# A change to a kernel

A Trainium2 kernel in raw Bass. Each change is traced through the code before it is run; then its result is given, and at the end why.

## The inputs

From the reference program:

~~~python
kernel_name = 'mk_cond_seq_d2_seqx_r8_16bda9'
~~~

The reference program's inputs, by name, type and shape:

~~~text
x: float32 [4, 256, 256]
cond_2048: float32 [4, 256]
pos_BxS: int32 [4, 256]
mask_1x1xSxS_ff0: float32 [1, 1, 256, 256]
mask_Bx1xSxS_bf1: bool [4, 1, 256, 256]
L0_cond_Wqkv: float32 [768, 256]
L0_cond_q_bias: float32 [256]
L0_cond_v_bias: float32 [256]
L0_cond_scale_mul_log: float32 [1, 16, 1, 1]
L0_cond_Wproj: float32 [256, 256]
L0_cond_bproj: float32 [256]
L0_cond_Wada: float32 [1536, 256]
L0_cond_bada: float32 [1536]
L0_cond_Wfc1: float32 [1024, 256]
L0_cond_bfc1: float32 [1024]
L0_cond_Wfc2: float32 [256, 1024]
L0_cond_bfc2: float32 [256]
L1_cond_norm_w: float32 [256, 256]
L1_cond_qkv_w: float32 [768, 256]
L1_cond_scale: float32 [4]
L1_cond_out_w: float32 [256, 256]
~~~

## The kernel

This version passes the check below. Parts that the changes do not touch are left out, as marked.

~~~python
from contextlib import ExitStack
import numpy as np
import concourse.bass as bass
from concourse import mybir
F32 = mybir.dt.float32
F32R = mybir.dt.float32r
BF16 = mybir.dt.bfloat16
I32 = mybir.dt.int32
ALU = mybir.AluOpType
ACT = mybir.ActivationFunctionType
AX = mybir.AxisListType
P = 128
B, L, C = 4, 256, 256
NT = B * L // P
TB = L // P
FC = C // P
H0, D0 = 16, C // 16
PAIRS = H0 // 2
SLOT = 64
H1, D1 = 4, C // 4
HID = 4 * C
HC = HID // P
# ... lines 23 to 27 left out
RING = 3
# ... lines 29 to 37 stand in the diff
    kind, b = stage.rstrip("0123456789"), stage[-1]
# ... lines 39 to 47 stand in the diff
        return [((w, t, u), "act") for t in tiles for w in ("qT", "kT") for u in range(2)]
    if kind in ("M", "MX", "X"):
# ... lines 50 to 63 left out
        return [(("aT", b), "dve"), (("pj", b), "dve")]
# ... lines 65 to 71 stand in the diff
        return [(("xT", 2, b), "act")] + [(("qk1", t), "act") for t in tiles] + [(("v1", b), "act")]
    if kind == "Rb":
        return [((w, t), "act") for t in tiles for w in ("q1T", "k1T0", "k1T1")]
    if kind in ("N", "NY", "Y"):
# ... lines 76 to 89 left out
        self.number, self.emptied = {}, {}
# ... lines 91 to 97 left out
        self.keys = list(self.number)
def positions(order, kinds):
    out = {}
    for stage in order:
        kind = stage.rstrip("0123456789")
        if kind in kinds:
            out[(kinds.index(kind), int(stage[-1]))] = len(out)
    return out
# ... lines 106 to 112 stand in the diff
        def sem(name):
            return ctx.enter_context(nc.semaphore(name))
        xs = sb("xs", [P, NT, C])
        x2 = sb("x2", [P, NT, C])
        wqkv_hi, wqkv_lo = (sb(n, [P, FC, 3 * C], F32R) for n in ("wqkv_hi", "wqkv_lo"))
        wp_hi, wp_lo = (sb(n, [P, FC, C], F32R) for n in ("wp_hi", "wp_lo"))
        wo_hi, wo_lo = (sb(n, [P, FC, C], F32R) for n in ("wo_hi", "wo_lo"))
# ... lines 120 to 126 stand in the diff
        ps = sb("ps", [P, 4, 2, TB, L])
# ... lines 128 to 132 left out
        o_raw = sb("o_raw", [P, 2, 2 * L])
        o_tok = sb("o_tok", [P, TB, C])
        at_hi, at_lo = (sb(n, [P, FC, L], F32R) for n in ("at_hi", "at_lo"))
        row = sb("row", [P, R_END])
        col = sb("col", [P, 24])
        rope_sb = sb("rope_sb", [P, TB, 2, D1 // 2])
        bias_sb = sb("bias_sb", [P, TB, L])
# ... lines 140 to 143 left out
        sel = sb("sel", [P, H1, P], F32R)
        silu = sb("silu", [P, 3, FC * B])
# ... lines 146 to 153 stand in the diff
        rstd = sb("rstd", [P, 3, B, TB])
# ... lines 155 to 160 stand in the diff
        sh1 = sb("sh1", [P, TB, 2 * H1])
# ... lines 162 to 164 left out
        cnt = sb("cnt", [P, 1])
        flag = sb("flag", [1, 1], I32)
        term = stage_a[:, 2048:2048 + C]
        wnorm_sb = gam[:, 0, :].rearrange("p (f n) -> p f n", f=FC)
        mask_u8 = o_tok[:, :, :].rearrange("p t n -> p (t n)").bitcast(mybir.dt.uint8)\
            .rearrange("p (b t k) -> p b t k", b=B, t=TB)
        sel_f = o_raw[:, 1, :].rearrange("p (h n) -> p h n", h=H1)
        srep = ps[:, 0].rearrange("p a b n -> p (a b n)").rearrange("p (c n) -> p c n", n=P)
# ... lines 173 to 180 stand in the diff
        w2_lo = kstk[:, 1, 8:16, :]
        gelu_u = ps[:, 0].rearrange("p a b n -> p (a b n)").rearrange("p (s n) -> p s n", s=2)
# ... lines 183 to 189 stand in the diff
        ring = ctx.enter_context(nc.psum_tensor("ring", [P, RING, 512], F32))
        pv = ctx.enter_context(nc.psum_tensor("pv", [P, 512], F32))
        s_col, s_row, s_bias, s_mask, s_rope, s_norm, s_wada, s_wq, s_wp, s_w1, s_w2, s_wq1, s_wo = (
            sem(f"in_{n}") for n in ("col", "row", "bias", "mask", "rope", "norm", "wada", "wq", "wp",
                                     "w1", "w2", "wq1", "wo"))
        s_x = [sem(f"in_x{b}") for b in range(B)]
        mask_ready = sem("mask_ready")
        kzero_ready = sem("k_stack_zeros_ready")
        const_ready = sem("const_ready")
        ring_full = sem("ring_full")
        ring_dve, ring_act = sem("ring_emptied_by_vector"), sem("ring_emptied_by_scalar")
        silu_exp, silu_ready, srep_ready = sem("silu_exp"), sem("silu_ready"), sem("srep_ready")
        sml_min = sem("scale_mul_log_clamped")
        mod_ready = sem("mod_ready")
        scales_ready = sem("scales_ready")
        flag_ready = sem("flag_ready")
        w_hi, w_lo_d, w_lo_p = sem("weights_hi"), sem("weights_lo_vector"), sem("weights_lo_pool")
        xb_ready = sem("x_bias_ready")
# ... lines 208 to 221 stand in the diff
        sq_u, z_ready, t_ready, h_ready, h_hi_ready, h_lo_ready = (
            sem(n) for n in ("gelu_square", "gelu_poly", "gelu_tanh", "gelu_out", "h_hi_ready",
                             "h_lo_ready"))
        s_out = sem("out_stored")
        dve_step, pool_step = sem("vector_step"), sem("pool_step")
        block = ctx.enter_context(nc.Block())
        def full(key):
            return ring_full, ring_plan.number[key] + 1
        def emptied(key):
            engine, value = ring_plan.emptied[key]
            return (ring_dve if engine == "dve" else ring_act), value
        def bank(key):
            return ring[:, ring_plan.number[key] % RING, :]
# ... lines 235 to 237 left out
        def stepper(eng, s):
            count = [0]
            def step(ins):
                count[0] += 1
                ins.then_inc(s, 1)
                eng.wait_ge(s, count[0])
# ... lines 244 to 250 stand in the diff
            def load_x(b):
                sp.dma_start(xs[:, TB * b:TB * b + TB, :], x_v[:, TB * b:TB * b + TB, :])\
# ... lines 253 to 273 stand in the diff
            sp.wait_ge(w_lo_d, 2)
            sp.dma_start(stage_b[:, :].rearrange("p (f n) -> p f n", f=HC),
                         wfc2.rearrange("(f p) n -> p f n", p=P)).then_inc(s_w2, 16)
# ... lines 277 to 299 left out
        def _(pool):
# ... lines 301 to 305 left out
            step(g.memset(ident[:, :], 0.0))
            step(g.affine_select(out=ident[:, :], in_=ident[:, :], compare_op=ALU.not_equal, fill=1.0, base=0,
# ... lines 308 to 315 stand in the diff
            g.memset(shs1[:, :].bitcast(F32), 0.0)
            for j in range(2):
                step(g.affine_select(out=sel_f, in_=sel_f, compare_op=ALU.not_equal,
                                     fill=1.0, base=-H1 * j, pattern=[[-1, H1], [0, P]],
                                     channel_multiplier=1))
            g.tensor_copy(sel[:, :, :], sel_f).then_inc(const_ready, 1)
            def rstd_of(kind, b):
# ... lines 323 to 328 stand in the diff
                if kind == "G":
                    pool.wait_ge(s_mask, 16)
                    g.tensor_scalar(mask_add[:, :, :, :], mask_u8, -1.0, -NEG, ALU.add, ALU.mult)\
                     .then_inc(mask_ready, 1)
                if kind == "Pa":
                    rstd_of(0, b)
                    for t in range(TB * b, TB * b + TB):
                        pool.wait_ge(*emptied(("qk", t)))
                        if t >= TB:
                            pool.wait_ge(stk_hi, t - TB + 1)
# ... lines 339 to 353 stand in the diff
                    pool.wait_ge(xh_ready, norm_no[(0, b)] + 1)
# ... lines 355 to 369 left out
                if kind == "Wb":
# ... lines 371 to 377 left out
                    g.tensor_tensor(wo_lo[:, :, :], stage_b[:, 0:FC * C].rearrange("p (f n) -> p f n", f=FC),
                                    wo_hi[:, :, :], ALU.subtract).then_inc(w_lo_p, 1)
                if kind == "F":
# ... lines 381 to 390 stand in the diff
                    for t in range(TB * b, TB * b + TB):
                        pool.wait_ge(*emptied(("qk1", t)))
                        if t >= TB:
                            pool.wait_ge(stk1_hi, t - TB + 1)
# ... lines 395 to 408 stand in the diff
                            pool.wait_ge(w_hi, 5)
                            pool.wait_ge(w_lo_p, 3)
                        if t >= TB:
                            pool.wait_ge(rope_done, t - TB + 1)
# ... lines 413 to 421 left out
        def _(act):
            a = nc.scalar
            def split_hi(s, amount, dst, src):
                act.wait_ge(s, amount)
                a.activation(dst, src, ACT.Copy).then_inc(w_hi, 1)
            def modulate(kind, b):
                key = ("xT", kind, b)
                n = norm_no[(kind, b)]
# ... lines 430 to 435 stand in the diff
                for f in range(FC):
                    if kind == 2:
                        ins = a.activation(xmt[:, f, :], src[:, f, :], ACT.Identity, bias=0.0,
                                           scale=mod[:, 8 + f, b:b + 1])
                    else:
                        ins = a.activation(xmt[:, f, :], src[:, f, :], ACT.Identity,
                                           bias=mod[:, 4 + 2 * kind + f, b:b + 1],
                                           scale=mod[:, 2 * kind + f, b:b + 1])
                ins.then_inc(ring_act, 1)
# ... lines 445 to 469 left out
            for stage in ORDER:
# ... lines 471 to 499 left out
                if kind == "Pb":
                    for t in range(TB * b, TB * b + TB):
# ... lines 502 to 508 stand in the diff
                        a.activation(s[:, H0:2 * H0, 32:48], q[:, H0:2 * H0], ACT.Copy).then_inc(stk_hi, 1)
                    for t in range(TB * b, TB * b + TB):
                        tok = slice((t % TB) * P, (t % TB) * P + P)
# ... lines 512 to 544 left out
                if kind == "F":
# ... lines 546 to 559 left out
                    def gelu_mid(j):
                        n = (HC // 2) * b + j
                        act.wait_ge(z_ready, n + 1)
                        a.activation(gelu_z[:, n % 2, :], gelu_z[:, n % 2, :], ACT.Tanh, scale=GELU_C * GELU_A)\
# ... lines 564 to 577 stand in the diff
                        a.activation(s[:, H1:2 * H1, D1:2 * D1], r[:, H1:2 * H1], ACT.Copy).then_inc(stk1_hi, 1)
                    for t in range(TB * b, TB * b + TB):
                        tok = slice((t % TB) * P, (t % TB) * P + P)
# ... lines 581 to 611 left out
        def _(pe):
            mm = nc.tensor.matmul
            bias_flag = [None]
            def claim(key):
                before = previous_in_bank(key)
                if before is not None:
                    pe.wait_ge(*emptied(before))
                return bank(key)
            def three(dst, lhs, rhs, start, stop):
                mm(dst, lhs[0], rhs[0], start=start, stop=False)
                mm(dst, lhs[0], rhs[1], start=False, stop=False)
                return mm(dst, lhs[1], rhs[0], start=False, stop=stop)
# ... lines 624 to 629 stand in the diff
                dst = claim(key)
                pe.wait_ge(xh_ready, norm_no[(kind, b)] + 1)
                transposes(dst, [xh[:, t, f * P:(f + 1) * P] for f in range(FC) for t in range(TB)])\
                    .then_inc(ring_full, 1)
# ... lines 634 to 725 left out
            def project(b, names, w, source):
# ... lines 727 to 732 left out
                for i in range(TB):
                    tok = slice(i * P, i * P + P)
                    for f in range(FC):
                        last = three(dst[:, i * C:(i + 1) * C], (at_hi[:, f, tok], at_lo[:, f, tok]),
                                     (w[0][:, f, :], w[1][:, f, :]), f == 0, f == FC - 1)
                last.then_inc(ring_full, 1)
            for stage in ORDER:
                kind, b = stage.rstrip("0123456789"), stage[-1]
# ... lines 741 to 754 stand in the diff
                                      col[:, f * B:(f + 1) * B], start=(f == 0), stop=(f == FC - 1))
                    last.then_inc(ring_full, 1)
# ... lines 757 to 763 stand in the diff
                        for f in range(FC):
                            last = mm(dst, srep[:, f * B + i, :], wada_sb[:, f, 0:2 * C], start=(f == 0), stop=(f == FC - 1))
                        last.then_inc(ring_full, 1)
# ... lines 767 to 771 left out
                if kind == "Pb":
                    if b == 0:
                        pe.wait_ge(const_ready, 2)
# ... lines 775 to 781 stand in the diff
                                transposes(dst, [flat[:, base + (4 * u + i) * P:base + (4 * u + i + 1) * P]
                                                 for i in range(4)]).then_inc(ring_full, 1)
# ... lines 784 to 797 left out
                if kind == "F":
# ... lines 799 to 801 left out
                    for j in range(HC // 2):
                        dst = claim(("f1", b, j))
                        for i in range(2):
                            c = slice((2 * j + i) * P, (2 * j + i + 1) * P)
                            for f in range(FC):
# ... lines 807 to 812 stand in the diff
                    dst = claim(("f2", b))
                    pe.wait_ge(h_lo_ready, (HC // 2) * (b + 1))
# ... lines 815 to 821 stand in the diff
                    norm_transposed(2, b)
# ... lines 823 to 825 left out
                if kind == "Rb":
                    for t in range(TB * b, TB * b + TB):
                        pe.wait_ge(stk1_hi, t + 1)
# ... lines 829 to 835 stand in the diff
                    if y is not None:
# ... lines 837 to 875 left out
                    if y is not None:
# ... lines 877 to 897 left out
                        transposes(dst, [o_raw[:, 1, i * P:(i + 1) * P] for i in range(4)]).then_inc(ring_full, 1)
# ... lines 899 to 901 left out
# ... lines 902 to 907 stand in the diff
                for i in range(TB):
                    step(v.bn_aggr(mv[:, kind, b, i, :], bnst[:, kind, b, i, :]))
                if kind < 2:
                    v.tensor_scalar(ve[:, kind, b, :], mv[:, kind, b, :, 1], LN_EPS, None, ALU.add).then_inc(stats_ready, 1)
# ... lines 912 to 915 left out
            def normalise(kind, b, src):
                n = norm_no[(kind, b)]
                dve.wait_ge(rstd_ready, stat_no[(kind, b)] + 1)
                if n >= 1:
                    dve.wait_ge(*full(("xT",) + norm_at[n - 1]))
                for i in range(TB):
                    mean = mv[:, kind, b, i, 0:1] if kind < 2 else zero_col[:, :]
                    ins = v.tensor_scalar(xh[:, i, :], src[:, TB * b + i, :], mean, rstd[:, kind, b, i:i + 1],
                                          ALU.subtract, ALU.mult)
                ins.then_inc(xh_ready, 1)
            def split_norm(kind, b):
                n = norm_no[(kind, b)]
                dve.wait_ge(*emptied(("xT", kind, b)))
                if n >= 2:
                    dve.wait_ge(*full(last_matmul_of_norm(*norm_at[n - 2])))
                step(v.tensor_copy(xm_hi[:, n % 2], xmt[:, :, :]))
                v.tensor_tensor(xm_lo[:, n % 2], xmt[:, :, :], xm_hi[:, n % 2], ALU.subtract).then_inc(xm_ready, 1)
# ... lines 933 to 975 left out
            def split_attention(key, n):
                dve.wait_ge(at_hi_ready, n + 1)
                v.tensor_tensor(at_lo[:, :, :], bank(key).rearrange("p (f n) -> p f n", f=FC), at_hi[:, :, :],
                                ALU.subtract).then_inc(ring_dve, 1)
            for stage in ORDER:
                kind, b = stage.rstrip("0123456789"), stage[-1]
# ... lines 982 to 992 stand in the diff
                    v.tensor_tensor(silu[:, 2, :], silu[:, 0, :], col[:, 0:FC * B], ALU.mult).then_inc(silu_ready, 1)
                    dve.wait_ge(silu_ready, 1)
                    v.tensor_copy(srep, silu[:, 2, :].unsqueeze(2).to_broadcast([P, FC * B, P]))\
# ... lines 996 to 1013 stand in the diff
                        dve.wait_ge(w_hi, n + 1)
# ... lines 1015 to 1020 stand in the diff
                         .then_inc(ring_dve, 1)
                if kind == "Pa":
# ... lines 1023 to 1033 left out
                    if b == 0:
                        dve.wait_ge(const_ready, 3)
                    for i in range(TB):
                        ins = v.tensor_tensor(vs[:, b % 3, i, :, 0:D0],
# ... lines 1038 to 1061 stand in the diff
                         .then_inc(stk_lo, 1)
# ... lines 1063 to 1080 left out
                if kind == "F":
# ... lines 1082 to 1088 left out
                    def gelu_out(j):
                        n = (HC // 2) * b + j
                        dve.wait_ge(t_ready, n + 1)
# ... lines 1092 to 1103 stand in the diff
                if kind == "E":
                    dve.wait_ge(*full(("f2", b)))
# ... lines 1106 to 1108 left out
                    v.scalar_tensor_tensor(x2[:, batch, :], bank(("f2", b)).rearrange("p (t n) -> p t n", t=TB), 0.5,
                                           gam2, ALU.mult, ALU.mult).then_inc(ring_dve, 1)
                    dve.wait_ge(*emptied(("f2", b)))
                    v.tensor_tensor(xs[:, batch, :], x2[:, batch, :], xs[:, batch, :], ALU.add).then_inc(x3_ready, 1)
                    dve.wait_ge(x3_ready, b + 1)
                    statistics(2, b, xs)
# ... lines 1115 to 1128 stand in the diff
                        bb = rope_b[:, t % 2, :].rearrange("p (g d) -> p g d", d=D1 // 2)
                        if t == 0:
                            dve.wait_ge(s_rope, 16)
# ... lines 1132 to 1137 left out
                        b4 = rope_b[:, t % 2, :].rearrange("p (h s d) -> p h s d", s=2, d=D1 // 2)
# ... lines 1139 to 1152 stand in the diff
                            ins = v.tensor_tensor(sr[:, 2 * H1:3 * H1, i * D1:(i + 1) * D1], r[:, H1:2 * H1],
                                                  s[:, H1:2 * H1, 0:D1], ALU.subtract)
                        ins.then_inc(stk1_lo, 1)
# ... lines 1156 to 1213 left out
    rows = np.concatenate([arr(L0_cond_q_bias), np.zeros(C, np.float32), arr(L0_cond_v_bias), arr(L0_cond_bproj),
                           arr(L0_cond_bfc2), arr(L0_cond_bada)[:2 * C], arr(L0_cond_scale_mul_log).reshape(-1),
                           arr(L1_cond_scale)])[None, :]
# ... lines 1217 to 1219 left out
    rope = np.stack([np.cos(theta), np.sin(theta)], axis=1).astype(np.float32)
# ... lines 1221 to 1237 left out
~~~

## The check

Each version is built for the chip and then run in the instruction-level simulator with its race detector on. The run must end, and the outputs must be finite and agree with the reference within bounds. A version can fail by a data race, a semaphore race, a deadlock, NaN or inf, wrong values, a read of memory that it has not written, or a refusal by the build. The simulator fills memory that was never written with NaN and refuses most reads of bytes that still belong to an earlier tile.

## Change 1, to the kernel above

~~~diff
--- before.py
+++ after.py
@@ -29,9 +29,9 @@
 R_QK, R_V, R_PF, R_GAM, R_SML, R_SC = 0, 512, 768, 1280, 1792, 1808
 R_END = 1812
 ORDER = ["A", "Wq", "Pa0", "G", "Pb0", "Pa1", "M0", "Pb1", "Pa2", "MX10", "Pb2", "J0", "Pa3", "MX21",
-         "Pb3", "J1", "MX32", "Wa", "J2", "X3", "Wb", "T0", "J3", "F0", "T1", "E0", "F1", "T2",
-         "E1", "F2", "T3", "E2", "F3", "Ra0", "E3", "Rb0", "Ra1", "N0", "Rb1", "Ra2",
-         "NY10", "Rb2", "O0", "Ra3", "NY21", "Rb3", "O1", "NY32", "O2", "Y3", "O3"]
+         "Pb3", "J1", "MX32", "Wa", "J2", "X3", "Wb", "T0", "J3", "F0", "F1", "E0", "F2", "E1", "F3",
+         "E2", "Ra0", "E3", "Rb0", "Ra1", "N0", "Rb1", "Ra2", "NY10", "Rb2", "O0", "Ra3", "NY21",
+         "Rb3", "O1", "NY32", "O2", "Y3", "O3"]
 def mx_units(m):
     return [(("mx", m, i // PAIRS, i % PAIRS), "dve") for i in range(TB * PAIRS)]
 def units_of(stage):
@@ -39,9 +39,9 @@
     b = int(b) if b.isdigit() else None
     tiles = [TB * b + i for i in range(TB)] if b is not None else []
     if kind == "A":
-        return [(("ada",), "dve"), (("flag",), "dve")]
+        return [(("ada",), "dve")]
     if kind == "G":
-        return [(("gam", i), "dve") for i in range(B)]
+        return [(("ada2",), "dve"), (("flag",), "dve")] + [(("gam", i), "dve") for i in range(B)]
     if kind == "Pa":
         return [(("xT", 0, b), "act")] + [(("qk", t), "dve") for t in tiles] + [(("v", b), "dve")]
     if kind == "Pb":
@@ -65,7 +65,8 @@
     if kind == "T":
         return [(("xT", 1, b), "act")]
     if kind == "F":
-        return [(("f1", b, j), "act") for j in range(HC // 2)]
+        out = [(("f1", b, j), "act") for j in range(HC // 2)]
+        return out[:1] + [(("xT", 1, b + 1), "act")] + out[1:] if b < B - 1 else out
     if kind == "E":
         return [(("f2", b), "dve")]
     if kind == "Ra":
@@ -106,7 +107,8 @@
 def build(nc, x, wqkv, wproj, wada, wfc1, wfc2, wnorm, wqkv1, wout1, cols, rows, rope, bias, mask, out):
     ring_plan = Ring(ORDER)
     stat_no = positions(ORDER, ["Pa", "J", "E"])
-    norm_no = positions(ORDER, ["Pa", "T", "Ra"])
+    norm_keys = [key[1:] for key in ring_plan.keys if key[0] == "xT"]
+    norm_no = {key: n for n, key in enumerate(norm_keys)}
     with ExitStack() as ctx:
         def sb(name, shape, dt=F32):
             return ctx.enter_context(nc.sbuf_tensor(name, shape, dt))
@@ -120,7 +122,7 @@
         stage_a = sb("stage_a", [P, FC * 6 * C])
         stage_b = sb("stage_b", [P, 2048])
         gam = sb("gam", [P, B, 2 * C])
-        stack = sb("stack", [P, TB, 2 * H0, SLOT])
+        stack = sb("stack", [P, TB, 2 * H0, SLOT], F32R)
         qstk = sb("qstk", [P, 2, PAIRS, L], F32R)
         kstk = sb("kstk", [P, 2, H0, L], F32R)
         vs = sb("vs", [P, 3, TB, H0, 32])
@@ -146,8 +148,8 @@
         mod = sb("mod", [P, 10, B])
         sm = sb("sm", [P, H0])
         sqs = sb("sqs", [P, 2 * H1])
-        half_neg = sb("half_neg", [P, 2 * H0])
-        half_pos = sb("half_pos", [P, 2 * H1])
+        half_neg = sb("half_neg", [P, TB])
+        half_pos = sb("half_pos", [P, H1])
         bnst = sb("bnst", [P, 3, B, TB, 6])
         mv = sb("mv", [P, 3, B, TB, 2])
         ve = sb("ve", [P, 3, B, TB])
@@ -155,6 +157,7 @@
         zero_col = sb("zero_col", [P, 1])
         ss = sb("ss", [P, TB, 2 * H0])
         rn = sb("rn", [P, TB, 2 * H0])
+        nt = sb("nt", [P, TB, 2 * H0])
         nm = sb("nm", [P, TB, 2, PAIRS])
         shp = sb("shp", [P, TB, 2, 2 * PAIRS])
         shs = sb("shs", [2 * 2 * PAIRS, L])
@@ -173,8 +176,9 @@
         wada_sb = stage_a[:, :].rearrange("p (f n) -> p f n", f=FC)
         rope_a = stage_a[:, 0:1024].rearrange("p (t n) -> p t n", t=2)
         rope_b = stage_a[:, 1024:2048].rearrange("p (t n) -> p t n", t=2)
-        h_hi = qstk[:, 0]
-        h_lo = qstk[:, 1]
+        stack_flat = stack[:, :, :, :].rearrange("p t h s -> p t (h s)")
+        h_hi = (qstk[:, 0], stack_flat[:, 0].rearrange("p (c n) -> p c n", c=HC))
+        h_lo = (qstk[:, 1], stack_flat[:, 1].rearrange("p (c n) -> p c n", c=HC))
         w1_hi = kstk[:, 0, 0:8, :].rearrange("p a b -> p (a b)").rearrange("p (f n) -> p f n", f=FC)
         w1_lo = kstk[:, 0, 8:16, :].rearrange("p a b -> p (a b)").rearrange("p (f n) -> p f n", f=FC)
         w2_hi = kstk[:, 1, 0:8, :]
@@ -183,7 +187,7 @@
         gelu_z = ps[:, 1].rearrange("p a b n -> p (a b n)").rearrange("p (s n) -> p s n", s=2)
         k1 = kstk[:, 0, :, :].rearrange("p (s w h) n -> p s w h n", s=2, w=2)
         q1 = kstk[:, 1, 0:8, :].rearrange("p (s h) n -> p s h n", s=2)
-        stk1 = stack[:, :, :, :].rearrange("p t h s -> p t (h s)")[:, :, 0:12 * P]\
+        stk1 = stack_flat[:, :, 0:12 * P]\
             .rearrange("p t (g n) -> p t g n", g=12)
         v1 = vs[:, :, :, :, :].rearrange("p s t h d -> p s t (h d)")[:, :, :, 0:C]
         psx = ctx.enter_context(nc.psum_tensor("psx", [P, 2, 2, TB, L], F32))
@@ -208,14 +212,14 @@
         x2_ready, x2b_ready, x3_ready = sem("x2_ready"), sem("x2_bias_ready"), sem("x3_ready")
         stats_ready, rstd_ready = sem("stats_ready"), sem("rstd_ready")
         xh_ready, xmt_ready, xm_ready = sem("xh_ready"), sem("xmt_ready"), sem("xm_ready")
-        sq_ready, ss_ready, rn_ready = sem("sq_ready"), sem("ss_ready"), sem("rn_ready")
+        sq_ready, seed_ready, rn_ready = sem("sq_ready"), sem("seed_ready"), sem("rn_ready")
         qn_ready, stk_hi, stk_lo = sem("qn_ready"), sem("stack_hi"), sem("stack_lo")
         stk_hi_first, stk1_hi_first = sem("stack_hi_first"), sem("stack1_hi_first")
         nm_ready, shp_ready, shift_in = sem("negmax_ready"), sem("shift_ready"), sem("shift_in")
         s_full, exp_done = sem("scores_full"), sem("exp_done")
         pv_full, pv_taken = sem("pv_full"), sem("pv_taken")
         at_hi_ready, at_ready = sem("at_hi_ready"), sem("at_ready")
-        sq1_ready, ss1_ready, rn1_ready = sem("sq1_ready"), sem("ss1_ready"), sem("rn1_ready")
+        sq1_ready, seed1_ready, rn1_ready = sem("sq1_ready"), sem("seed1_ready"), sem("rn1_ready")
         cos_done, rope_done = sem("cos_done"), sem("rope_done")
         stk1_hi, stk1_lo = sem("stack1_hi"), sem("stack1_lo")
         sh1_ready = sem("shift1_ready")
@@ -244,7 +248,7 @@
             return step
         def last_matmul_of_norm(kind, b):
             return [("v", b), ("f1", b, HC // 2 - 1), ("v1", b)][kind]
-        norm_at = {n: key for key, n in norm_no.items()}
+        norm_at = norm_keys
         @block.sync
         def _(sp):
             x_v = x.rearrange("(t p) c -> p t c", p=P)
@@ -253,21 +257,28 @@
                   .then_inc(s_x[b], 16)
             sp.dma_start(col[:, :], cols).then_inc(s_col, 16)
             load_x(0)
-            sp.dma_start(wada_sb, wada.rearrange("(f p) n -> p f n", p=P)).then_inc(s_wada, 16)
+            wada_v = wada.rearrange("(f p) n -> p f n", p=P)
+            def load_wada(a, b_):
+                sp.dma_start(wada_sb[:, :, a:b_], wada_v[:, :, a:b_]).then_inc(s_wada, 16)
+            load_wada(2 * C, 3 * C)
+            load_wada(4 * C, 5 * C)
             sp.dma_start(stage_b[:, 0:FC * 3 * C].rearrange("p (f n) -> p f n", f=FC),
                          wqkv.rearrange("(f p) n -> p f n", p=P)).then_inc(s_wq, 16)
-            sp.dma_start(row[:, :], rows.to_broadcast([P, R_END]))\
-              .then_inc(s_row, 16)
+            sp.dma_start(row[:, :], rows.to_broadcast([P, R_END])).then_inc(s_row, 16)
+            load_wada(3 * C, 4 * C)
+            load_wada(5 * C, 6 * C)
+            load_wada(0, 2 * C)
+            sp.dma_start(wnorm_sb, wnorm.rearrange("(f p) n -> p f n", p=P)).then_inc(s_norm, 16)
+            load_x(1)
             sp.dma_start(stage_b[:, FC * 3 * C:FC * 4 * C].rearrange("p (f n) -> p f n", f=FC),
                          wproj.rearrange("(f p) n -> p f n", p=P)).then_inc(s_wp, 16)
-            for b in range(1, B):
-                load_x(b)
-            sp.dma_start(wnorm_sb, wnorm.rearrange("(f p) n -> p f n", p=P)).then_inc(s_norm, 16)
+            load_x(2)
+            load_x(3)
             sp.dma_start(bias_sb[:, :, :], bias.rearrange("(t p) k -> p t k", p=P)).then_inc(s_bias, 16)
             sp.dma_start(rope_sb[:, :, :, :], rope.rearrange("(t p) s d -> p t s d", p=P)).then_inc(s_rope, 16)
             sp.dma_start(mask_u8, mask.rearrange("b (t p) k -> p b t k", p=P)).then_inc(s_mask, 16)
             sp.wait_ge(*emptied(("gam", B - 1)))
-            sp.wait_ge(*emptied(("ada",)))
+            sp.wait_ge(*emptied(("ada2",)))
             sp.dma_start(stage_a[:, 0:FC * HID].rearrange("p (f n) -> p f n", f=FC),
                          wfc1.rearrange("(f p) n -> p f n", p=P)).then_inc(s_w1, 16)
             sp.wait_ge(w_hi, 2)
@@ -308,8 +319,8 @@
                                  pattern=[[-1, P]], channel_multiplier=1))
             g.tensor_copy(ident_b[:, :], ident[:, :])
             g.memset(ones[:, :], 1.0).then_inc(const_ready, 1)
-            step(g.memset(stack[:, :, :, 48:64], 0.0))
-            g.memset(stack[:, :, H0:2 * H0, 48:50], 1.0).then_inc(const_ready, 1)
+            step(g.memset(stack[:, :, :, 48:64].bitcast(F32), 0.0))
+            g.memset(stack[:, :, H0:2 * H0, 48:50].bitcast(F32), 1.0).then_inc(const_ready, 1)
             step(g.memset(vs[:, :, :, :, 16:32], 0.0))
             g.memset(vs[:, :, :, :, 16:17], 1.0).then_inc(const_ready, 1)
             step(g.memset(sel_f, 0.0))
@@ -323,6 +334,14 @@
                 pool.wait_ge(stats_ready, stat_no[(kind, b)] + 1)
                 g.tensor_tensor(rstd[:, kind, b, :], ve[:, kind, b, :], half_neg[:, 0:TB], ALU.pow)\
                  .then_inc(rstd_ready, 1)
+            def inverse_root(seeded, b, n):
+                pool.wait_ge(seeded, b + 1)
+                y, x_, t = rn[:, :, 0:n], ss[:, :, 0:n], nt[:, :, 0:n]
+                for _ in range(3):
+                    step(g.tensor_tensor(t, x_, y, ALU.mult))
+                    step(g.tensor_tensor(t, t, y, ALU.mult))
+                    step(g.tensor_scalar(t, t, -0.5, 1.5, ALU.mult, ALU.add))
+                    step(g.tensor_tensor(y, y, t, ALU.mult))
             for stage in ORDER:
                 kind, b = stage.rstrip("0123456789"), stage[-1]
                 b = int(b) if b.isdigit() else None
@@ -339,15 +358,11 @@
                             pool.wait_ge(stk_lo, t - TB + 1)
                         g.tensor_tensor(qn[:, t % TB, :], qk[:, t % TB, :], qk[:, t % TB, :], ALU.mult)\
                          .then_inc(sq_ready, 1)
-                    for t in range(TB * b, TB * b + TB):
-                        pool.wait_ge(ss_ready, t + 1)
-                        if t >= TB:
-                            pool.wait_ge(qn_ready, t - TB + 1)
-                        step(g.tensor_tensor(rn[:, t % TB, :], ss[:, t % TB, :], half_neg[:, :], ALU.pow))
-                        if t == 0:
-                            pool.wait_ge(scales_ready, 1)
-                        g.tensor_tensor(rn[:, t % TB, 0:H0], rn[:, t % TB, 0:H0], sm[:, :], ALU.mult)\
-                         .then_inc(rn_ready, 1)
+                    inverse_root(seed_ready, b, 2 * H0)
+                    if b == 0:
+                        pool.wait_ge(scales_ready, 1)
+                    g.tensor_tensor(rn[:, :, 0:H0], rn[:, :, 0:H0], sm[:, :].unsqueeze(1).to_broadcast([P, TB, H0]),
+                                    ALU.mult).then_inc(rn_ready, 1)
                 if kind == "J":
                     tiles = slice(TB * b, TB * b + TB)
                     pool.wait_ge(*emptied(("gam", b)))
@@ -381,10 +396,8 @@
                     for j in range(HC // 2):
                         n = (HC // 2) * b + j
                         pool.wait_ge(h_hi_ready, n + 1)
-                        if b >= 1:
-                            pool.wait_ge(*full(("f2", b - 1)))
-                        g.tensor_tensor(h_lo[:, 2 * j:2 * j + 2, :], gelu_u[:, n % 2, :].rearrange("p (a n) -> p a n", a=2),
-                                        h_hi[:, 2 * j:2 * j + 2, :], ALU.subtract).then_inc(h_lo_ready, 1)
+                        g.tensor_tensor(h_lo[b % 2][:, 2 * j:2 * j + 2, :], gelu_u[:, n % 2, :].rearrange("p (a n) -> p a n", a=2),
+                                        h_hi[b % 2][:, 2 * j:2 * j + 2, :], ALU.subtract).then_inc(h_lo_ready, 1)
                 if kind == "E":
                     rstd_of(2, b)
                 if kind == "Ra":
@@ -395,14 +408,9 @@
                             pool.wait_ge(stk1_lo, t - TB + 1)
                         g.tensor_tensor(qn[:, t % TB, :], qk[:, t % TB, :], qk[:, t % TB, :], ALU.mult)\
                          .then_inc(sq1_ready, 1)
-                    for t in range(TB * b, TB * b + TB):
-                        pool.wait_ge(ss1_ready, t + 1)
-                        if t >= TB:
-                            pool.wait_ge(rope_done, t - TB + 1)
-                        step(g.tensor_tensor(rn[:, t % TB, 0:2 * H1], ss[:, t % TB, 0:2 * H1],
-                                             half_neg[:, 0:2 * H1], ALU.pow))
-                        g.tensor_tensor(rn[:, t % TB, 0:2 * H1], rn[:, t % TB, 0:2 * H1], sqs[:, :], ALU.mult)\
-                         .then_inc(rn1_ready, 1)
+                    inverse_root(seed1_ready, b, 2 * H1)
+                    g.tensor_tensor(rn[:, :, 0:2 * H1], rn[:, :, 0:2 * H1],
+                                    sqs[:, :].unsqueeze(1).to_broadcast([P, TB, 2 * H1]), ALU.mult).then_inc(rn1_ready, 1)
                     for t in range(TB * b, TB * b + TB):
                         if t == 0:
                             pool.wait_ge(s_rope, 16)
@@ -430,6 +438,8 @@
                 act.wait_ge(*full(key))
                 if n == 0:
                     act.wait_ge(mod_ready, 1)
+                if kind == 1 and b == 0:
+                    act.wait_ge(mod_ready, 2)
                 if n >= 1:
                     act.wait_ge(xm_ready, n)
                 src = bank(key).rearrange("p (f n) -> p f n", f=FC)
@@ -502,7 +512,7 @@
                         act.wait_ge(qn_ready, t + 1)
                         if t >= TB:
                             act.wait_ge(*full(("kT", t - TB, 1)))
-                        s = stack[:, t % TB].bitcast(F32R)
+                        s = stack[:, t % TB]
                         q = qn[:, t % TB, :].rearrange("p (h d) -> p h d", d=D0)
                         a.activation(s[:, :, 0:16], q, ACT.Copy).then_inc(stk_hi_first, 1)
                         a.activation(s[:, 0:H0, 16:32], q[:, 0:H0], ACT.Copy)
@@ -564,14 +574,16 @@
                          .then_inc(t_ready, 1)
                     for j in range(HC // 2):
                         gelu_in(j)
+                        if j == 0 and b < B - 1:
+                            modulate(1, b + 1)
                         if j >= 1:
                             gelu_mid(j - 1)
                     gelu_mid(HC // 2 - 1)
                 if kind == "Rb":
                     for t in range(TB * b, TB * b + TB):
                         act.wait_ge(rope_done, t + 1)
-                        act.wait_ge(*full(("k1T1", t - TB) if t >= TB else ("kT", NT - 1, 1)))
-                        s = stk1[:, t % TB].bitcast(F32R)
+                        act.wait_ge(*full(("k1T1", t - TB) if t >= TB else ("f2", B - 1)))
+                        s = stk1[:, t % TB]
                         r = qn[:, t % TB, :].rearrange("p (h d) -> p h d", d=D1)
                         a.activation(s[:, 0:H1, 0:D1], r[:, 0:H1], ACT.Copy)
                         a.activation(s[:, H1:2 * H1, 0:D1], r[:, H1:2 * H1], ACT.Copy).then_inc(stk1_hi_first, 1)
@@ -624,6 +636,12 @@
             def transposes(dst, sources, idt=None):
                 for i, src in enumerate(sources):
                     last = nc.tensor.transpose(dst[:, i * P:(i + 1) * P], src, ident[:, :])
+                return last
+            def adaptive(dst, chunks):
+                for j in chunks:
+                    for f in range(FC):
+                        last = mm(dst[:, B * j:B * j + B], wada_sb[:, f, 2 * C + j * P:2 * C + (j + 1) * P],
+                                  silu[:, 2, f * B:(f + 1) * B], start=(f == 0), stop=(f == FC - 1))
                 return last
             def norm_transposed(kind, b):
                 key = ("xT", kind, b)
@@ -741,14 +759,14 @@
                 b = int(b) if b.isdigit() else None
                 if kind == "A":
                     pe.wait_ge(const_ready, 1)
-                    pe.wait_ge(s_wada, 16)
+                    pe.wait_ge(s_wada, 32)
+                    pe.wait_ge(silu_ready, 1)
+                    adaptive(claim(("ada",)), (0, 1, 4, 5)).then_inc(ring_full, 1)
+                if kind == "G":
+                    pe.wait_ge(s_wada, 80)
                     pe.wait_ge(s_norm, 16)
-                    pe.wait_ge(silu_ready, 1)
-                    dst = claim(("ada",))
-                    for j in range(8):
-                        for f in range(FC):
-                            mm(dst[:, B * j:B * j + B], wada_sb[:, f, 2 * C + j * P:2 * C + (j + 1) * P],
-                               silu[:, 2, f * B:(f + 1) * B], start=(f == 0), stop=(f == FC - 1))
+                    dst = claim(("ada2",))
+                    adaptive(dst, (2, 3, 6, 7))
                     for j in range(FC):
                         for f in range(FC):
                             last = mm(dst[:, B * (8 + j):B * (9 + j)], wnorm_sb[:, f, j * P:(j + 1) * P],
@@ -757,7 +775,6 @@
                     dst = claim(("flag",))
                     pe.wait_ge(flag_ready, 1)
                     mm(dst[0:1, 0:1], cnt[:, :], ones[:, 0:1], start=True, stop=True).then_inc(ring_full, 1)
-                if kind == "G":
                     pe.wait_ge(srep_ready, 1)
                     for i in range(B):
                         dst = claim(("gam", i))
@@ -775,7 +792,7 @@
                     for t in range(TB * b, TB * b + TB):
                         pe.wait_ge(stk_hi, t + 1)
                         pe.wait_ge(stk_lo, t + 1)
-                        flat = stack[:, t % TB].rearrange("p h s -> p (h s)")
+                        flat = stack_flat[:, t % TB].bitcast(F32)
                         for w, base in (("qT", 0), ("kT", H0 * SLOT)):
                             for u in range(2):
                                 dst = claim((w, t, u))
@@ -807,6 +824,8 @@
                                 last = three(dst[:, i * L:(i + 1) * L], (w1_hi[:, f, c], w1_lo[:, f, c]),
                                              operand(1, b, f, slice(0, L)), f == 0, f == FC - 1)
                         last.then_inc(ring_full, 1)
+                        if j == 0 and b < B - 1:
+                            norm_transposed(1, b + 1)
                 if kind == "E":
                     if b == 0:
                         pe.wait_ge(w_lo_p, 2)
@@ -815,7 +834,7 @@
                     for i in range(TB):
                         tok = slice(i * P, i * P + P)
                         for c in range(HC):
-                            last = three(dst[:, i * C:(i + 1) * C], (h_hi[:, c, tok], h_lo[:, c, tok]),
+                            last = three(dst[:, i * C:(i + 1) * C], (h_hi[b % 2][:, c, tok], h_lo[b % 2][:, c, tok]),
                                          (w2_hi[:, c, :], w2_lo[:, c, :]), c == 0, c == HC - 1)
                     last.then_inc(ring_full, 1)
                 if kind == "Ra":
@@ -829,7 +848,7 @@
                         pe.wait_ge(stk1_lo, t + 1)
                         for i, w in enumerate(("q1T", "k1T0", "k1T1")):
                             dst = claim((w, t))
-                            transposes(dst, [stk1[:, t % TB, 4 * i + h, :] for h in range(H1)]).then_inc(ring_full, 1)
+                            transposes(dst, [stk1[:, t % TB, 4 * i + h, :].bitcast(F32) for h in range(H1)]).then_inc(ring_full, 1)
                 if kind in ("N", "NY", "Y"):
                     m = int(stage[-2]) if kind == "NY" else (b if kind == "N" else None)
                     y = b if kind in ("NY", "Y") else None
@@ -902,6 +921,26 @@
         def _(dve):
             v = nc.vector
             step = stepper(dve, dve_step)
+            def adaptive(key, firsts, with_norm):
+                dve.wait_ge(*full(key))
+                src = bank(key)[:, 0:10 * B].rearrange("p (j n) -> p j n", n=B)
+                for j in firsts:
+                    last = v.tensor_tensor(mod[:, j:j + 2, :], src[:, j:j + 2, :],
+                                           col[:, 8 + j:10 + j].unsqueeze(2).to_broadcast([P, 2, B]), ALU.add)
+                    if j < 4:
+                        step(last)
+                if with_norm:
+                    last = v.tensor_scalar(mod[:, 8:10, :], src[:, 8:10, :], 1.0, None, ALU.add)
+                last.then_inc(ring_dve, 1)
+                dve.wait_ge(*emptied(key))
+                v.tensor_scalar(mod[:, firsts[0]:firsts[0] + 2, :], mod[:, firsts[0]:firsts[0] + 2, :], 1.0, None,
+                                ALU.add).then_inc(mod_ready, 1)
+            def seed(b, n, least, seeded):
+                y, x_, t = rn[:, :, 0:n], ss[:, :, 0:n], nt[:, :, 0:n]
+                step(least)
+                step(v.tensor_scalar(t.bitcast(I32), x_.bitcast(I32), 1, None, ALU.logical_shift_right))
+                v.tensor_scalar(y.bitcast(I32), t.bitcast(I32), -1.0, float(0x5f3759df), ALU.mult, ALU.add)\
+                 .then_inc(seeded, 1)
             def statistics(kind, b, src):
                 for i in range(TB):
                     step(v.bn_stats(bnst[:, kind, b, i, :], src[:, TB * b + i, :]))
@@ -982,11 +1021,6 @@
                 b = int(b) if b.isdigit() else None
                 tiles = [TB * b + i for i in range(TB)] if b is not None else []
                 if kind == "A":
-                    for s in range(2):
-                        pair = kstk[:, s, :, :].rearrange("p (a c) n -> p a c n", c=2)
-                        v.memset(pair[0:SLOT, :, 1, :].bitcast(F32), 0.0)
-                        ins = v.memset(pair[SLOT:P, :, 0, :].bitcast(F32), 0.0)
-                    ins.then_inc(kzero_ready, 1)
                     dve.wait_ge(silu_exp, 1)
                     step(v.tensor_scalar(silu[:, 1, :], silu[:, 0, :], 1.0, None, ALU.add))
                     step(v.reciprocal(silu[:, 0, :], silu[:, 1, :]))
@@ -996,18 +1030,7 @@
                      .then_inc(srep_ready, 1)
                     dve.wait_ge(s_row, 16)
                     v.tensor_scalar(sm[:, :], row[:, R_SML:R_SML + H0], LOG100, None, ALU.min).then_inc(sml_min, 1)
-                    dve.wait_ge(*full(("ada",)))
-                    src = bank(("ada",))[:, 0:10 * B].rearrange("p (j n) -> p j n", n=B)
-                    step(v.tensor_tensor(mod[:, 0:8, :], src[:, 0:8, :], col[:, 8:16].unsqueeze(2).to_broadcast([P, 8, B]),
-                                         ALU.add))
-                    v.tensor_scalar(mod[:, 8:10, :], src[:, 8:10, :], 1.0, None, ALU.add).then_inc(ring_dve, 1)
-                    v.tensor_scalar(mod[:, 0:4, :], mod[:, 0:4, :], 1.0, None, ALU.add).then_inc(mod_ready, 1)
-                    dve.wait_ge(s_bias, 16)
-                    step(v.tensor_scalar(bias_sb[:, :, :], bias_sb[:, :, :], -3.0e38, None, ALU.max))
-                    v.tensor_scalar(o_raw[:, 0, :], bias_sb[:, :, :].rearrange("p t n -> p (t n)"), 0.0, None,
-                                    ALU.not_equal, ALU.add, accum_out=cnt[:, :]).then_inc(flag_ready, 1)
-                    dve.wait_ge(*full(("flag",)))
-                    v.tensor_copy(flag[:, :], bank(("flag",))[0:1, 0:1]).then_inc(ring_dve, 1)
+                    adaptive(("ada",), (0, 4), False)
                 if kind == "Wq":
                     for n, (hi, lo, src) in enumerate(((wqkv_hi, wqkv_lo, stage_b[:, 0:FC * 3 * C]),
                                                        (wp_hi, wp_lo, stage_b[:, FC * 3 * C:FC * 4 * C]))):
@@ -1015,6 +1038,18 @@
                         v.tensor_tensor(lo[:, :, :], src.rearrange("p (f n) -> p f n", f=FC), hi[:, :, :], ALU.subtract)\
                          .then_inc(w_lo_d, 1)
                 if kind == "G":
+                    for s in range(2):
+                        pair = kstk[:, s, :, :].rearrange("p (a c) n -> p a c n", c=2)
+                        v.memset(pair[0:SLOT, :, 1, :].bitcast(F32), 0.0)
+                        ins = v.memset(pair[SLOT:P, :, 0, :].bitcast(F32), 0.0)
+                    ins.then_inc(kzero_ready, 1)
+                    dve.wait_ge(s_bias, 16)
+                    step(v.tensor_scalar(bias_sb[:, :, :], bias_sb[:, :, :], -3.0e38, None, ALU.max))
+                    v.tensor_scalar(o_raw[:, 0, :], bias_sb[:, :, :].rearrange("p t n -> p (t n)"), 0.0, None,
+                                    ALU.not_equal, ALU.add, accum_out=cnt[:, :]).then_inc(flag_ready, 1)
+                    adaptive(("ada2",), (2, 6), True)
+                    dve.wait_ge(*full(("flag",)))
+                    v.tensor_copy(flag[:, :], bank(("flag",))[0:1, 0:1]).then_inc(ring_dve, 1)
                     for i in range(B):
                         dve.wait_ge(*full(("gam", i)))
                         v.tensor_tensor(gam[:, i, :], bank(("gam", i)), row[:, R_GAM:R_GAM + 2 * C], ALU.add)\
@@ -1038,24 +1073,26 @@
                                               bank(("v", b))[:, i * C:(i + 1) * C].rearrange("p (a d) -> p a d", d=D0),
                                               row[:, R_V:R_V + C].rearrange("p (a d) -> p a d", d=D0), ALU.add)
                     ins.then_inc(ring_dve, 1)
+                    if b >= 1:
+                        dve.wait_ge(rn_ready, b)
                     for t in tiles:
                         dve.wait_ge(sq_ready, t + 1)
-                        if t >= TB:
-                            dve.wait_ge(rn_ready, t - TB + 1)
                         step(v.tensor_reduce(ss[:, t % TB, :], qn[:, t % TB, :].rearrange("p (h d) -> p h d", d=D0),
                                              AX.X, ALU.add))
-                        v.tensor_scalar(ss[:, t % TB, :], ss[:, t % TB, :], 1e-24, None, ALU.max).then_inc(ss_ready, 1)
+                    if b >= 1:
+                        dve.wait_ge(qn_ready, TB * b)
+                    seed(b, 2 * H0, v.tensor_scalar(ss[:, :, :], ss[:, :, :], 1e-24, None, ALU.max), seed_ready)
                 if kind == "Pb":
+                    dve.wait_ge(rn_ready, b + 1)
                     for t in tiles:
-                        dve.wait_ge(rn_ready, t + 1)
                         v.tensor_tensor(qn[:, t % TB, :].rearrange("p (h d) -> p h d", d=D0),
                                         qk[:, t % TB, :].rearrange("p (h d) -> p h d", d=D0),
                                         rn[:, t % TB, :].unsqueeze(2).to_broadcast([P, 2 * H0, D0]), ALU.mult)\
                          .then_inc(qn_ready, 1)
                     for t in tiles:
                         dve.wait_ge(stk_hi_first, t + 1)
-                        s = stack[:, t % TB]
-                        sr = s.bitcast(F32R)
+                        sr = stack[:, t % TB]
+                        s = sr.bitcast(F32)
                         q = qn[:, t % TB, :].rearrange("p (h d) -> p h d", d=D0)
                         v.tensor_tensor(sr[:, 0:H0, 32:48], q[:, 0:H0], s[:, 0:H0, 0:16], ALU.subtract)
                         v.tensor_tensor(sr[:, H0:2 * H0, 16:32], q[:, H0:2 * H0], s[:, H0:2 * H0, 0:16], ALU.subtract)\
@@ -1092,12 +1129,18 @@
                         v.scalar_tensor_tensor(gelu_u[:, n % 2, :], gelu_z[:, n % 2, :], 1.0, gelu_u[:, n % 2, :],
                                                ALU.add, ALU.mult).then_inc(h_ready, 1)
                         dve.wait_ge(h_ready, n + 1)
-                        if b >= 1:
-                            dve.wait_ge(*full(("f2", b - 1)))
-                        v.tensor_copy(h_hi[:, 2 * j:2 * j + 2, :], gelu_u[:, n % 2, :].rearrange("p (a n) -> p a n", a=2))\
+                        if b >= 2:
+                            dve.wait_ge(*full(("f2", b - 2)))
+                        if b == 1:
+                            dve.wait_ge(*full(("kT", NT - 1, 1)))
+                        v.tensor_copy(h_hi[b % 2][:, 2 * j:2 * j + 2, :], gelu_u[:, n % 2, :].rearrange("p (a n) -> p a n", a=2))\
                          .then_inc(h_hi_ready, 1)
+                    if b < B - 1:
+                        normalise(1, b + 1, x2)
                     for j in range(HC // 2):
                         gelu_poly(j)
+                        if j == 0 and b < B - 1:
+                            split_norm(1, b + 1)
                         if j >= 1:
                             gelu_out(j - 1)
                     gelu_out(HC // 2 - 1)
@@ -1115,14 +1158,16 @@
                 if kind == "Ra":
                     normalise(2, b, xs)
                     split_norm(2, b)
+                    if b >= 1:
+                        dve.wait_ge(rn1_ready, b)
                     for t in tiles:
                         dve.wait_ge(sq1_ready, t + 1)
-                        if t >= TB:
-                            dve.wait_ge(rn1_ready, t - TB + 1)
                         step(v.tensor_reduce(ss[:, t % TB, 0:2 * H1], qn[:, t % TB, :].rearrange("p (h d) -> p h d", d=D1),
                                              AX.X, ALU.add))
-                        v.tensor_scalar(ss[:, t % TB, 0:2 * H1], ss[:, t % TB, 0:2 * H1], 1e-6, None, ALU.add)\
-                         .then_inc(ss1_ready, 1)
+                    if b >= 1:
+                        dve.wait_ge(rope_done, TB * b)
+                    seed(b, 2 * H1, v.tensor_scalar(ss[:, :, 0:2 * H1], ss[:, :, 0:2 * H1], 1e-6, None, ALU.add),
+                         seed1_ready)
                 if kind == "Rb":
                     for t in tiles:
                         x_ = qk[:, t % TB, :].rearrange("p (g d) -> p g d", d=D1 // 2)
@@ -1139,14 +1184,14 @@
                         r4 = qn[:, t % TB, :].rearrange("p (h s d) -> p h s d", s=2, d=D1 // 2)
                         v.tensor_tensor(r4[:, :, 0, :], a4[:, :, 0, :], b4[:, :, 1, :], ALU.subtract)
                         step(v.tensor_tensor(r4[:, :, 1, :], a4[:, :, 1, :], b4[:, :, 0, :], ALU.add))
-                        dve.wait_ge(rn1_ready, t + 1)
+                        dve.wait_ge(rn1_ready, b + 1)
                         r = qn[:, t % TB, :].rearrange("p (h d) -> p h d", d=D1)
                         v.tensor_tensor(r, r, rn[:, t % TB, 0:2 * H1].unsqueeze(2).to_broadcast([P, 2 * H1, D1]), ALU.mult)\
                          .then_inc(rope_done, 1)
                     for t in tiles:
                         dve.wait_ge(stk1_hi_first, t + 1)
-                        s = stk1[:, t % TB]
-                        sr = s.bitcast(F32R)
+                        sr = stk1[:, t % TB]
+                        s = sr.bitcast(F32)
                         r = qn[:, t % TB, :].rearrange("p (h d) -> p h d", d=D1)
                         v.tensor_tensor(sr[:, 0:H1, D1:2 * D1], r[:, 0:H1], s[:, 0:H1, 0:D1], ALU.subtract)
                         for i in range(2):
~~~

### Trace

1. Diff, in order.
   - `ORDER`: T1 to T3 go, and F(b+1) precedes E(b).
   - `units_of`: `flag` and new `ada2` move to G; `("xT",1,b+1)` becomes the second unit of F.
   - `norm_no` is numbered from ring keys.
   - `stack` becomes F32R. `half_neg` and `half_pos` shrink. `nt` [P,2,32] is new.
   - `h_hi`/`h_lo` become pairs: qstk, and stack for odd b.
   - `seed_ready`/`seed1_ready` replace `ss_ready`/`ss1_ready`.
   - SP: wada is loaded by five DMAs on `s_wada`; the other loads are reordered.
   - Pool: memsets go through bitcasts, and `inverse_root` replaces pow.
   - ACT: a wait on `mod_ready` 2, `modulate(1,b+1)` in F, and Rb waiting for f2(3).
   - PE: `adaptive`, waits on `s_wada` of 32 and 80, and a transpose inside F.
   - DVE: `adaptive`, `seed`, moved memsets and flag count, the h slots, and norms inside F.

2. wada columns. `adaptive` on PE reads `2 * C + j * P`. Chunks 0,1 are columns 512 to 767 and chunks 4,5 are 1024 to 1279, which are exactly `load_wada(2 * C, 3 * C)` and `load_wada(4 * C, 5 * C)`. Chunks 2,3 and 6,7 are 768 to 1023 and 1280 to 1535, the third and fourth loads; the gam columns 0 to 511 are the fifth. The column split is correct.

3. The `s_wada` counts. Each load does `.then_inc(s_wada, 16)`, so five loads give 80. PE in A does `pe.wait_ge(s_wada, 32)` and then reads the first two loads' columns. Question: do only loads 1 and 2 feed the value 32? SP issues wada 1, wada 2, wqkv, row, wada 3, wada 4, wada 5 with no `sp.wait_ge` between them. Nothing holds loads 3 to 5 until PE has passed its wait.
   The Trainium skill's DMA page says that one DMA's 16 counts come from up to 16 independent engines, that completion is not FIFO per issuing engine, and that two DMAs in flight sharing a semaphore can let a wait pass before the earlier one has landed. For example, loads 1, 2 and 3 may contribute 16, 12 and 4: the total is 32 while four engines of load 2 are outstanding. The engine-local order of the strongly ordered increment does not help across engines.
   The wait can therefore be met by different sets of increments, and the matmul's read of columns 1024 to 1279 is not ordered after load 2. The x loads instead use one semaphore per batch, `s_x = [sem(f"in_x{b}") ...]`. The suspicion stays open as a fault.

4. The wait on 80 in G equals the full sum of all five loads, so no subset reaches it. `pe.wait_ge(s_norm, 16)` covers wnorm. This one closes.

5. `mod` on DVE. A writes rows 0:2 and 4:6 and then adds 1 to 0:2; G writes 2:4, 6:8 and 8:10, then adds 1 to 2:4. With kind 0, ACT reads rows f and 4+f after `mod_ready` 1. With kind 1 it reads rows 2+f and 6+f after `act.wait_ge(mod_ready, 2)`. Kind 2 is later. The add on rows 0:2 follows `step(last)`. In G the row 6 operation is not stepped, but the norm operation behind it carries the increment and VectorE's queue is strict FIFO; row 6 is not read again on DVE. Closed.

6. Ring order in F0. The plan is f1(0,0), xT(1,1), f1(0,1), and so on. PE issues f1 j=0 and then `norm_transposed(1, b + 1)`; ACT does `gelu_in(0)` and then `modulate`. They agree. G's plan of ada2, flag, gam matches PE and DVE; DVE raises `flag_ready` before `adaptive`, so PE's flag matmul is not blocked by a cycle.

7. Norm numbers: (0,0..3) are 0 to 3, (1,0..3) are 4 to 7, and kind 2 is 8 to 11. At F0, (1,1) has n=5: `split_norm` waits for norm 3's last matmul, `("v",3)`. At F1, n=6 waits for `("f1",0,7)`, which PE issued in F0. At F2, n=7 waits for `("f1",1,7)`. All are earlier on PE. `normalise` at F0 waits for full xT(1,0), from T0. `modulate` waits for `xm_ready` n, whose split is from the preceding F or T. Does this deadlock? DVE's `normalise` stands before `gelu_poly(0)`, and ACT's modulate stands behind only `gelu_in(0)`; no cycle appears in the printed lines.

8. h slots. b=0 and 2 use qstk, b=1 and 3 use stack; each stack slice is 32·64 = 2048 elements, that is 8·256. b=1 waits for full kT(7,1), the last stack transpose. b=2 waits for f2(0) and b=3 for f2(1), and E0 precedes F2, E1 precedes F3. Pool's low part waits on `h_hi_ready`, inheriting those. Rb waits for `("f2", B - 1)` before refilling stack; DVE's low halves follow `stk1_hi_first`. Closed.

9. `seed`. The shift and the multiply-add run on I32 views. The magic value near 2^30 rounds by at most tens of units in fp32, harmless in an initial guess. Three Newton steps take about 3.4e-2 to 1.7e-3, then near 5e-6, then to fp32 rounding. At 1e-24 the guess is near 1e12 and stays finite. `nt` is written by DVE before the Pool uses it.

10. Reuse of ss, nt and rn. For b=1 DVE waits `rn_ready` 1, so Pool has finished b=0; `qn_ready` 2 says the DVE reads of rn are complete. For b=3 the values are 3 and 6. L1 has `rn1_ready` b and `rope_done` 2b. One increment per batch matches `rn_ready, b + 1` in Pb.

11. Smaller items. `half_neg[:, 0:TB]` fits [P,2]; the readers of `half_pos` are left out. F32R stack memsets use `.bitcast(F32)` and the transposes read F32 views. `kzero_ready` is still raised once, in G, before Pb0. The w1 load now waits for emptied `ada2` and gam 3, which covers all wada readers.

12. Weighing. The schedules, slots and arithmetic close on the printed lines. What remains is step 3: `pe.wait_ge(s_wada, 32)` is reachable by increments of loads 3 to 5 that are in flight with loads 1 and 2. It is structural, and PE meets it in stage A. The same flaw leaves the read of wada unordered, but the ambiguous wait is its direct form and is met first. The forecast is a semaphore race, with some doubt left over how strictly the detector treats DMAs of one queue.

Verdict before the run: it fails with a semaphore race (chance of passing: 16 in 100).

### Result

The version failed with a semaphore race.

~~~text
SemaphoreRace: PE (I-1181) waits for semaphore $106 in_wada >= 32, which can be met by SP (I-54) (incremented it to 16), SP (I-55) (incremented it to 32) and also by SP (I-59) (incremented it to 64), SP (I-60) (incremented it to 80): on hardware the wait may pass after either.
~~~

## Trying a fix

Step 3 found it: loads 1 and 2 (I-54, I-55) raise `in_wada` to 16 and 32, while I-59 and I-60, loads 4 and 5 by issue order, reach 64 and 80. Stage A's wait on 32 needs a semaphore that loads 3 to 5 never touch.

~~~diff
--- before.py
+++ after.py
@@ -198,4 +198,5 @@
                                      "w1", "w2", "wq1", "wo"))
         s_x = [sem(f"in_x{b}") for b in range(B)]
+        s_wada_rest = sem("in_wada_rest")
         mask_ready = sem("mask_ready")
         kzero_ready = sem("k_stack_zeros_ready")
@@ -259,14 +260,14 @@
             load_x(0)
             wada_v = wada.rearrange("(f p) n -> p f n", p=P)
-            def load_wada(a, b_):
-                sp.dma_start(wada_sb[:, :, a:b_], wada_v[:, :, a:b_]).then_inc(s_wada, 16)
-            load_wada(2 * C, 3 * C)
-            load_wada(4 * C, 5 * C)
+            def load_wada(a, b_, s):
+                sp.dma_start(wada_sb[:, :, a:b_], wada_v[:, :, a:b_]).then_inc(s, 16)
+            load_wada(2 * C, 3 * C, s_wada)
+            load_wada(4 * C, 5 * C, s_wada)
             sp.dma_start(stage_b[:, 0:FC * 3 * C].rearrange("p (f n) -> p f n", f=FC),
                          wqkv.rearrange("(f p) n -> p f n", p=P)).then_inc(s_wq, 16)
             sp.dma_start(row[:, :], rows.to_broadcast([P, R_END])).then_inc(s_row, 16)
-            load_wada(3 * C, 4 * C)
-            load_wada(5 * C, 6 * C)
-            load_wada(0, 2 * C)
+            load_wada(3 * C, 4 * C, s_wada_rest)
+            load_wada(5 * C, 6 * C, s_wada_rest)
+            load_wada(0, 2 * C, s_wada_rest)
             sp.dma_start(wnorm_sb, wnorm.rearrange("(f p) n -> p f n", p=P)).then_inc(s_norm, 16)
             load_x(1)
@@ -764,5 +765,5 @@
                     adaptive(claim(("ada",)), (0, 1, 4, 5)).then_inc(ring_full, 1)
                 if kind == "G":
-                    pe.wait_ge(s_wada, 80)
+                    pe.wait_ge(s_wada_rest, 48)
                     pe.wait_ge(s_norm, 16)
                     dst = claim(("ada2",))
~~~

Stage A's wait on 32 now equals everything that `s_wada` ever receives, and stage G's wait on 48 equals the three loads on `s_wada_rest`; neither has a substitute increment. PE passed the first wait earlier, so G still has all columns. The cost is one semaphore and no SBUF. Load order is unchanged. The main risk is a second fault, in the moved norms, the stack aliases or the left-out lines, that this message hid. Chance of passing: 80 in 100.

The patched version passed the check.

The pass confirms the cause, and the patch cures it: each wait now needs the full sum of its own semaphore. It orders nothing further, and all five loads, their order and the early start of stage A stay. The cost is one semaphore. The printed lines show no other load with a partial wait of this kind. No hunk was tested alone, and the patched version was not run on a chip.

## Why change 1 failed

The deciding rule is on the Trainium skill's DMA page: two DMAs in flight on one semaphore can let a wait pass before the earlier one has landed. Before the change a single wada load fed `s_wada`, so PE's wait for 16 was its full sum.

A chip would be exposed too: the matmul could read its columns before they land. The skill page reports such stale reads on trn2; this kernel's case is not run there.

The trace in hindsight. Step 3 decided it, and its example 16 + 12 + 4 = 32 is sound.

Step 7 names keys that do not exist. `HC` is 1024 / 128 = 8, so `("f1", b, HC // 2 - 1)` is f1(b,3): F1 waits for `("f1",0,3)` and F2 for `("f1",1,3)`, not for index 7. PE still issues both in the preceding F, so the step's conclusion stands.

Step 11 left the readers of `half_pos` open as unprinted. The patched version keeps the rest of the change, so its pass settles, for the check only, the doubts over ring order, deadlock, h slots and the seed. Step 12's doubt about DMAs of one queue is settled by the message: the detector counts their completions as unordered here.

To carry over. When one load is split into several DMAs on one semaphore, check each wait for a partial sum: unless the later DMAs are held back, a wait on that semaphore by itself proves that any one has landed only at the full sum of all that increment it.
